# A change to a kernel

A Trainium2 kernel in Tile for eight cores. Each change is traced through the code before it is run; then its result is given, and at the end why.

## The inputs

From the reference program:

~~~python
kernel_name = 'mk_adj_resnorm_d2_adj_r2_be95af'
~~~

The reference program's inputs, by name, type and shape, before any split over the cores:

~~~text
x: bfloat16 [64, 128, 384]
adj: bfloat16 [64, 128, 128]
L0_gnn_W_left: bfloat16 [2, 384, 384]
L0_gnn_W_right: bfloat16 [2, 384, 384]
L0_gnn_W_lin: bfloat16 [2, 384, 384]
L0_gnn_b_lin: bfloat16 [2, 384]
L0_gnn_ln_a: bfloat16 [2, 384]
L0_gnn_ln_b: bfloat16 [2, 384]
L1_gnn_Wq: bfloat16 [384, 384]
L1_gnn_Wk: bfloat16 [384, 384]
L1_gnn_Wv: bfloat16 [384, 384]
L1_gnn_bv: bfloat16 [384]
L1_gnn_Wo: bfloat16 [384, 384]
L1_gnn_bo: bfloat16 [384]
~~~

## The kernel

This version passes the check below.

~~~python
import math
from contextlib import ExitStack
from concourse import mybir
import concourse.tile as tile
from concourse.libnrt import PhysicalAddress, get_dma_mask_from_physical, logical_to_physical_core_id
BF = mybir.dt.bfloat16
F32 = mybir.dt.float32
AF = mybir.ActivationFunctionType
OP = mybir.AluOpType
CORES = ("core_a", "core_b", "hbm")
H = 384
NB = 8
SIZES = (1, 1, 1, 1, 1, 1, 1, 1)
NS = len(SIZES)
FIRST = [sum(SIZES[:s]) for s in range(NS)]
TEMPER_INV = float(1.0 / (384.0 ** 0.5))
SCALE = float(384.0 ** -0.5)
BESSEL = float((384.0 / 383.0) ** 0.5)
LOGK = -22.0
KS = float(math.exp(LOGK))
LAT = {"PE": 197.0, "ACT": 155.0, "DVE": 135.0, "POOL": 85.0, "SP": 0.0}
STAGGER = 4000.000000
BANKS = {"b": 8}
BIAS = {"DVE": 200.000000, "POOL": 300.000000}
def input_shard_spec():
    return {"x": (CORES, None, None), "adj": (CORES, None, None)}
class Task:
    __slots__ = ("eng", "fn", "deps", "acq", "rel", "s", "succ", "cp", "ndep", "ready", "idx")
    def __init__(self, eng, fn, deps, acq, rel, s, ready, idx):
        self.eng, self.fn, self.acq, self.rel, self.s, self.ready, self.idx = eng, fn, acq, rel, s, ready, idx
        self.deps = [d for d in deps if d is not None]
        self.succ, self.cp, self.ndep = [], 0.0, len(self.deps)
        for d in self.deps:
            d.succ.append(self)
class Plan:
    def __init__(self):
        self.tasks = []
    def add(self, eng, fn, deps=(), acq=None, rel=None, s=0, ready=0.0):
        t = Task(eng if isinstance(eng, dict) else dict([eng]), fn, deps, acq, rel, s, ready, len(self.tasks))
        self.tasks.append(t)
        return t
    def run(self):
        for t in reversed(self.tasks):
            t.cp = min(t.eng.values()) + max([d.cp for d in t.succ], default=0.0) + max(LAT[e] for e in t.eng)
        free = {}
        slots = {k: [0.0] * n for k, n in BANKS.items()}
        pending = [t for t in self.tasks if t.ndep == 0]
        left = len(self.tasks)
        while left:
            best = None
            for t in pending:
                ready = t.ready
                if t.acq:
                    have = sorted(slots[t.acq[0]])
                    if len(have) < t.acq[1]:
                        continue
                    ready = max(ready, have[t.acq[1] - 1])
                e, d = min(t.eng.items(), key=lambda q: max(ready, free.get(q[0], 0.0)) + q[1] + BIAS.get(q[0], 0.0))
                st = max([ready] + list(free.values())) if e == "ALL" else max(ready, free.get(e, 0.0))
                key = (st, -(t.cp - t.s), t.idx)
                if best is None or key < best[0]:
                    best = (key, t, e, st, d)
            assert best is not None, "the banks are all held"
            _, t, e, st, d = best
            pending.remove(t)
            left -= 1
            if t.acq:
                have = sorted(slots[t.acq[0]])
                slots[t.acq[0]] = have[t.acq[1]:]
            end = st + d
            if e == "ALL":
                for g in ("PE", "ACT", "DVE", "POOL"):
                    free[g] = end
            else:
                free[e] = end
            if t.rel:
                slots[t.rel[0]] += [end + LAT[e]] * t.rel[1]
            if t.fn is not None:
                t.fn(e)
            for c in t.succ:
                c.ndep -= 1
                c.ready = max(c.ready, end + (LAT[e] if e != "PE" or "PE" not in c.eng else 0.0))
                if c.ndep == 0:
                    pending.append(c)
        return max(free.values())
def mm(n, k=1):
    return k * (0.515 * n + 3.0)
def act(n, ptr=0, sb=False):
    return 0.833 * n + (92.0 if sb else 50.0) + 93.0 * ptr
def dve(n, x=1.0):
    return 1.04 * n / x + 65.0
def kernel(tc: tile.TileContext, ins: dict, outs: list) -> None:
    nc = tc.nc
    out = outs[0]
    V, S, G, PE = nc.vector, nc.scalar, nc.gpsimd, nc.tensor
    plan = Plan()
    add = plan.add
    with ExitStack() as es:
        cst = es.enter_context(tc.sbuf_pool(name="cst", bufs=1))
        big = es.enter_context(tc.sbuf_pool(name="big", bufs=1))
        wk = es.enter_context(tc.sbuf_pool(name="wk", bufs=4))
        sm = es.enter_context(tc.sbuf_pool(name="sm", bufs=8))
        ps = es.enter_context(tc.psum_pool(name="ps", bufs=8))
        def bank(shape, dt=F32):
            return ps.tile(shape, dt, name="bk", tag="b", bufs=8)
        x_sb = cst.tile([128, NB, H], BF, name="x_sb")
        adj_sb = cst.tile([128, NB, 128], BF, name="adj_sb")
        w = {}
        at = {}
        xin = ins["x"].rearrange("b p f -> p b f")
        ain = ins["adj"].rearrange("b p f -> p b f")
        clock = [1280.0]
        def arrive(key, busy):
            clock[0] += busy
            at[key] = clock[0] + 1000.0
        def span(s):
            return slice(FIRST[s], FIRST[s] + SIZES[s])
        def load_w(key, src, eng):
            w[key] = cst.tile([128, 3, H], BF, name="w_" + key)
            eng.dma_start(out=w[key][:], in_=src.rearrange("(c p) h -> p c h", p=128))
            arrive(key, 880)
        def load_bc(key, src, eng):
            w[key] = cst.tile([128, H], BF, name="w_" + key)
            eng.dma_start(out=w[key][:], in_=src.rearrange("(o f) -> o f", o=1).broadcast_to([128, H]))
            arrive(key, 380)
        def load_col(key, dst, src):
            nc.sync.dma_start(out=dst, in_=src.rearrange("(c p) -> p c", p=128), allow_slow_non_contiguous=True)
            arrive(key, 280)
        def load_x(s, eng):
            eng.dma_start(out=x_sb[:, span(s)], in_=xin[:, span(s)])
            arrive("x%d" % s, 295 * SIZES[s])
        def per_stream(name, shape):
            return [big.tile(shape(SIZES[s]), BF, name="%s%d" % (name, s)) for s in range(NS)]
        hl = per_stream("hl", lambda g: [128, g, H + 1])
        vv = per_stream("vv", lambda g: [128, g, 12, 33])
        hT = per_stream("hT", lambda g: [128, 3, g * 128])
        gT = per_stream("gT", lambda g: [128, 3, 2, g * 128])
        qk = per_stream("qk", lambda g: [128, 3, 2, g * 128])
        adjT = per_stream("adjT", lambda g: [128, g, 128])
        M2 = per_stream("M2", lambda g: [128, g, 2, 128])
        EA = per_stream("EA", lambda g: [128, g, 128])
        x1 = per_stream("x1", lambda g: [128, g, H])
        sends = per_stream("sd", lambda g: [128, g, H])
        wT = {}
        def load_wT(key, src):
            wT[key] = cst.tile([128, 3, H], BF, name="wT_" + key)
            nc.sync.dma_start_transpose(out=wT[key][:], in_=src[:, :])
            arrive("T" + key, 1250)
        def load_xT(s):
            nc.sync.dma_start_transpose(out=hT[s][:], in_=ins["x"][span(s)].rearrange("b p f -> (b p) f"))
            arrive("xT%d" % s, 400 * SIZES[s])
        def load_adjT(s):
            nc.sync.dma_start_transpose(out=adjT[s][:].rearrange("p b n -> p (b n)"), in_=ins["adj"][span(s)].rearrange("b p f -> (b p) f"))
            arrive("aT%d" % s, 150 + 125 * SIZES[s])
        abT = cst.tile([128, 2, 3], BF, name="abT")
        bvT = cst.tile([128, 3], BF, name="bvT")
        def load_adj(s):
            nc.sync.dma_start(out=adj_sb[:, span(s)], in_=ain[:, span(s)])
            arrive("adj%d" % s, 110 + 180 * SIZES[s])
            load_adjT(s)
        load_xT(0)
        load_w("L0", ins["L0_gnn_W_left"][0], nc.scalar)
        load_w("R0", ins["L0_gnn_W_right"][0], nc.scalar)
        load_adj(0)
        load_wT("N0", ins["L0_gnn_W_lin"][0])
        load_bc("bl0", ins["L0_gnn_b_lin"][0], nc.sync)
        load_xT(1)
        load_adj(1)
        load_col("aT", abT[:, 0], ins["L0_gnn_ln_a"][0])
        load_col("bT", abT[:, 1], ins["L0_gnn_ln_b"][0])
        load_w("L1", ins["L0_gnn_W_left"][1], nc.sync)
        load_xT(2)
        load_adj(2)
        load_w("R1", ins["L0_gnn_W_right"][1], nc.sync)
        load_wT("N1", ins["L0_gnn_W_lin"][1])
        for s in range(3, NS):
            load_xT(s)
            load_adj(s)
        load_bc("bl1", ins["L0_gnn_b_lin"][1], nc.sync)
        load_bc("a1", ins["L0_gnn_ln_a"][1], nc.sync)
        load_bc("b1", ins["L0_gnn_ln_b"][1], nc.sync)
        load_x(0, nc.sync)
        for k, n in (("q", "Wq"), ("k", "Wk"), ("v", "Wv"), ("o", "Wo")):
            load_wT(k, ins["L1_gnn_" + n])
        load_col("bv", bvT[:], ins["L1_gnn_bv"])
        load_bc("bo", ins["L1_gnn_bo"], nc.sync)
        for s in range(1, NS):
            load_x(s, nc.sync)
        ident = cst.tile([128, 128], BF, name="ident")
        G.memset(ident[:], 1.0)
        heat = bank([128, 128])
        for _ in range(30):
            PE.matmul(heat[:], lhsT=ident[:], rhs=ident[:], start=True, stop=True)
        G.affine_select(out=ident[:], in_=ident[:], compare_op=OP.is_equal, fill=0.0, base=0, pattern=[[-1, 128]], channel_multiplier=1)
        half = cst.tile([128, 2], F32, name="half")
        nhalf = cst.tile([128, 2], F32, name="nhalf")
        G.memset(half[:], 0.5)
        logk = cst.tile([128, 1], F32, name="logk")
        G.memset(logk[:], LOGK)
        G.memset(nhalf[:], -0.5)
        abF = cst.tile([128, 2, 3], F32, name="abF")
        for s in range(NS):
            G.memset(hl[s][:, :, H:H + 1], 1.0)
            G.memset(vv[s][:, :, :, 32:33], 1.0)
        def copy(e, o, i):
            if e == "ACT":
                S.copy(out=o, in_=i)
            elif e == "DVE":
                V.tensor_copy(out=o, in_=i)
            else:
                G.tensor_copy(out=o, in_=i)
        ab_t = add(("DVE", 70), lambda e: V.tensor_copy(out=abF[:], in_=abT[:]), ready=at["bT"])
        nb1 = cst.tile([128, H], BF, name="nb1")
        nb1_t = add(("DVE", 170), lambda e: V.tensor_scalar(out=nb1[:], in0=w["b1"][:], scalar1=-1.0, scalar2=None, op0=OP.mult), ready=at["b1"])
        bob = {}
        def bo_pe(e):
            rep = wk.tile([128, 3, 128], BF, name="rep", bufs=1)
            V.tensor_copy(out=rep[:], in_=bvT[:].rearrange("p (c o) -> p c o", o=1).broadcast_to([128, 3, 128]))
            bob["p"] = p = bank([128, H])
            for c in range(3):
                PE.matmul(p[:], lhsT=rep[:, c, :], rhs=wT["o"][:, c, :], start=(c == 0), stop=(c == 2))
        bo_p = add(("PE", mm(H, 3)), bo_pe, acq=("b", 1), ready=max(at["bo"], at["To"]))
        bo_t = add(("DVE", dve(H)), lambda e: V.tensor_tensor(out=w["bo"][:], in0=bob["p"][:], in1=w["bo"][:], op=OP.add), [bo_p], rel=("b", 1))
        def tok_transpose(s, src_fn, deps, evac, ready=0.0):
            box = {}
            def pe(e):
                box["t"] = t = bank([128, 3, SIZES[s] * 128], BF)
                for c in range(3):
                    for b in range(SIZES[s]):
                        PE.transpose(t[:, c, b * 128:(b + 1) * 128], src_fn(b, c), ident[:])
            p = add(("PE", mm(128, 3 * SIZES[s])), pe, deps, acq=("b", 1), s=FIRST[s] * STAGGER, ready=ready)
            return evac(box, p)
        def stream(s):
            GB = SIZES[s]
            TOK = GB * 128
            bs = range(GB)
            T = lambda eng, fn, deps=(), **k: add(eng, fn, deps, s=FIRST[s] * STAGGER, **k)
            ht = []
            htr = at["xT%d" % s]
            m0 = T(("POOL", 90 + 130 * GB), lambda e: G.affine_select(out=M2[s][:, :, 0, :], in_=adjT[s][:], compare_op=OP.is_ge, fill=0.0, base=0, pattern=[[0, GB], [-1, 128]], channel_multiplier=1), ready=at["aT%d" % s])
            m1 = T(("POOL", 90 + 130 * GB), lambda e: G.affine_select(out=M2[s][:, :, 1, :], in_=adj_sb[:, span(s), :], compare_op=OP.is_gt, fill=0.0, base=0, pattern=[[0, GB], [1, 128]], channel_multiplier=-1), ready=at["adj%d" % s])
            xb_t = [T(("POOL", 866), lambda e, b=b: G.tensor_tensor(out=x_sb[:, FIRST[s] + b, :], in0=x_sb[:, FIRST[s] + b, :], in1=w["b1"][:], op=OP.add), ready=max(at["b1"], at["x%d" % s])) for b in bs]
            for l in range(2):
                gt = []
                for hc in range(3):
                    box = {}
                    def g_pe(e, hc=hc, box=box, l=l):
                        box["p"] = p = bank([128, 2, TOK])
                        for side, key in enumerate(("L%d" % l, "R%d" % l)):
                            for oc in range(3):
                                PE.matmul(p[:, side], lhsT=w[key][:, oc, hc * 128:(hc + 1) * 128], rhs=hT[s][:, oc, :], start=(oc == 0), stop=(oc == 2))
                    p = T(("PE", mm(TOK, 6)), g_pe, ht, acq=("b", 1), ready=max(at["R%d" % l], htr))
                    gt.append(T({"ACT": act(2 * TOK), "DVE": dve(2 * TOK)}, lambda e, hc=hc, box=box: copy(e, gT[s][:, hc], box["p"][:]), [p], rel=("b", 1)))
                hlt = []
                for b in bs:
                    box = {}
                    def h_pe(e, b=b, box=box, l=l):
                        box["p"] = p = bank([128, H])
                        for hc in range(3):
                            PE.matmul(p[:], lhsT=hT[s][:, hc, b * 128:(b + 1) * 128], rhs=wT["N%d" % l][:, hc, :], start=(hc == 0), stop=(hc == 2))
                    p = T(("PE", mm(H, 3)), h_pe, ht, acq=("b", 1), ready=max(at["TN%d" % l], htr))
                    hlt.append(T(("DVE", dve(H)), lambda e, b=b, box=box, l=l: V.tensor_tensor(out=hl[s][:, b, 0:H], in0=box["p"][:], in1=w["bl%d" % l][:], op=OP.add), [p], rel=("b", 1), ready=at["bl%d" % l]))
                st = {}
                def u_pe(e, st=st):
                    st["u"] = up = bank([128, GB, 2, 128])
                    for b in bs:
                        for hc in range(3):
                            PE.matmul(up[:, b], lhsT=hT[s][:, hc, b * 128:(b + 1) * 128], rhs=gT[s][:, hc, :, b * 128:(b + 1) * 128], start=(hc == 0), stop=(hc == 2))
                def prod(e, st=st):
                    st["prod"] = t = wk.tile([128, GB, 2, 128], BF, name="prod")
                    V.tensor_tensor(out=t[:], in0=st["u"][:], in1=M2[s][:], op=OP.mult)
                def usum(e, st=st):
                    st["us"] = t = wk.tile([128, GB, 128], BF, name="us")
                    eng = V if e == "DVE" else G
                    eng.tensor_tensor(out=t[:], in0=st["prod"][:, :, 0, :], in1=st["prod"][:, :, 1, :], op=OP.add)
                def uexp(e, st=st):
                    st["ex"] = t = wk.tile([128, GB, 128], BF, name="ex")
                    S.activation(out=t[:], in_=st["us"][:], func=AF.Exp, scale=TEMPER_INV, bias=logk[:])
                def emul(e, st=st):
                    st["eT"] = t = wk.tile([128, GB, 128], BF, name="eT")
                    eng = V if e == "DVE" else G
                    eng.tensor_tensor(out=t[:], in0=st["ex"][:], in1=adjT[s][:], op=OP.mult)
                p = T(("PE", mm(256, 3 * GB)), u_pe, gt + ht, acq=("b", 1))
                p = T(("DVE", dve(2 * TOK)), prod, [p, m0, m1], rel=("b", 1))
                p = T({"DVE": dve(TOK, 2), "POOL": 90 + 2.08 * TOK}, usum, [p])
                p = T(("ACT", act(TOK, 1, True)), uexp, [p])
                et = T({"DVE": dve(TOK, 2), "POOL": 90 + 2.08 * TOK}, emul, [p])
                st["mv"], st["den"], st["c"], st["z"] = [None], [None], [None] * GB, [None] * GB
                ln = []
                for b in bs:
                    def c_pe(e, b=b, st=st):
                        st["c"][b] = c = bank([128, H + 1])
                        PE.matmul(c[:], lhsT=st["eT"][:, b, :], rhs=hl[s][:, b, :], start=True, stop=True)
                    def c_st(e, b=b, st=st):
                        if st["mv"][0] is None:
                            st["mv"][0] = sm.tile([128, GB, 2], F32, name="mv")
                            st["den"][0] = sm.tile([128, GB], F32, name="den")
                        c = st["c"][b]
                        q = sm.tile([128, 6], F32, name="st")
                        V.bn_stats(out=q[:], in_=c[:, 0:H])
                        V.bn_aggr(out=st["mv"][0][:, b, :], in_=q[:])
                        V.tensor_scalar(out=st["den"][0][:, b:b + 1], in0=c[:, H:H + 1], scalar1=1e-10 * KS, scalar2=1e-3, op0=OP.add, op1=OP.mult)
                    p = T(("PE", mm(H)), c_pe, [et, hlt[b]], acq=("b", 1))
                    ln.append(T(("DVE", 732), c_st, [p]))
                def powr(e, st=st):
                    st["sd"] = t = sm.tile([128, GB], F32, name="sdv")
                    G.tensor_tensor(out=t[:], in0=st["mv"][0][:, :, 1], in1=half[:, 0:GB], op=OP.pow)
                def small(e, st=st):
                    rr = sm.tile([128, GB], F32, name="rr")
                    V.scalar_tensor_tensor(out=rr[:], in0=st["sd"][:], scalar=BESSEL, in1=st["den"][0][:], op0=OP.mult, op1=OP.add)
                    st["r"] = r = sm.tile([128, GB], F32, name="r")
                    V.reciprocal(out=r[:], in_=rr[:])
                    st["nb"] = nb = sm.tile([128, GB], F32, name="nb")
                    V.scalar_tensor_tensor(out=nb[:], in0=st["mv"][0][:, :, 0], scalar=-1.0, in1=r[:], op0=OP.mult, op1=OP.mult)
                p = T(("POOL", 345 + 160 * GB), powr, ln)
                p = T(("DVE", 477), small, [p])
                zt = []
                for b in bs:
                    def zf(e, b=b, st=st):
                        st["z"][b] = z = wk.tile([128, H], BF, name="z", bufs=10)
                        if e == "ACT":
                            S.activation(out=z[:], in_=st["c"][b][:, 0:H], func=AF.Identity, scale=st["r"][:, b:b + 1], bias=st["nb"][:, b:b + 1])
                        else:
                            V.tensor_scalar(out=z[:], in0=st["c"][b][:, 0:H], scalar1=st["r"][:, b:b + 1], scalar2=st["nb"][:, b:b + 1], op0=OP.mult, op1=OP.add)
                    zt.append(T({"ACT": act(H, 2), "DVE": 585}, zf, [p], rel=("b", 1)))
                if l == 0:
                    def relu(box, p):
                        r = []
                        for c in range(3):
                            r.append(T(("ACT", act(TOK, 2)), lambda e, c=c: S.activation(out=hT[s][:, c, :], in_=box["t"][:, c, :], func=AF.Relu, scale=abF[:, 0, c:c + 1], bias=abF[:, 1, c:c + 1]), [p, ab_t], rel=("b", 1) if c == 2 else None))
                        return r
                    ht = tok_transpose(s, lambda b, c, st=st: st["z"][b][:, c * 128:(c + 1) * 128], zt, relu)
            xs = [x_sb[:, FIRST[s] + b, :] for b in bs]
            ea = T(("ACT", act(TOK, 0, True)), lambda e: S.activation(out=EA[s][:], in_=adjT[s][:], func=AF.Exp), ready=at["aT%d" % s])
            f = {"mv": [None]}
            ln = []
            for b in bs:
                z = lambda b=b, st=st: st["z"][b]
                def m1f(e, z=z):
                    (V if e == "DVE" else G).tensor_tensor(out=z()[:], in0=z()[:], in1=w["a1"][:], op=OP.mult)
                def a1f(e, z=z):
                    V.tensor_tensor(out=z()[:], in0=z()[:], in1=nb1[:], op=OP.max)
                def resid(e, z=z, b=b):
                    (V if e == "DVE" else G).tensor_tensor(out=xs[b], in0=z()[:], in1=xs[b], op=OP.add)
                def stats(e, b=b):
                    if f["mv"][0] is None:
                        f["mv"][0] = sm.tile([128, GB, 2], F32, name="mvx")
                    q = sm.tile([128, 6], F32, name="st")
                    V.bn_stats(out=q[:], in_=xs[b])
                    V.bn_aggr(out=f["mv"][0][:, b, :], in_=q[:])
                p = T({"DVE": dve(H, 2), "POOL": 866}, m1f, [zt[b]], ready=at["b1"])
                p = T(("DVE", dve(H, 2)), a1f, [p, nb1_t])
                p = T({"DVE": dve(H, 2), "POOL": 866}, resid, [p, xb_t[b]])
                ln.append(T(("DVE", 671), stats, [p]))
            def pw(e):
                f["r"] = r = sm.tile([128, GB], F32, name="rx")
                G.tensor_scalar(out=r[:], in0=f["mv"][0][:, :, 1], scalar1=1e-5, scalar2=None, op0=OP.add)
                G.tensor_tensor(out=r[:], in0=r[:], in1=nhalf[:, 0:GB], op=OP.pow)
            p = T(("POOL", 740 + 160 * GB), pw, ln)
            x1t = []
            for b in bs:
                x1t.append(T({"DVE": 290}, lambda e, b=b: (V if e == "DVE" else G).tensor_scalar(out=x1[s][:, b, :], in0=xs[b], scalar1=f["mv"][0][:, b, 0:1], scalar2=f["r"][:, b:b + 1], op0=OP.subtract, op1=OP.mult), [p]))
            trp = []
            def ev(box, p):
                trp.append(p)
                return [T({"DVE": dve(3 * TOK, 2), "ACT": act(3 * TOK)}, lambda e: copy(e, hT[s][:], box["t"][:]), [p], rel=("b", 1))]
            ht = tok_transpose(s, lambda b, c: x1[s][:, b, c * 128:(c + 1) * 128], x1t, ev)
            x1b = [T({"POOL": 866, "DVE": dve(H, 2)}, lambda e, b=b: (V if e == "DVE" else G).tensor_tensor(out=x1[s][:, b, :], in0=x1[s][:, b, :], in1=w["bo"][:], op=OP.add), [trp[0], bo_t]) for b in bs]
            qkt = []
            for c in range(3):
                box = {}
                def qk_pe(e, c=c, box=box):
                    box["p"] = p = bank([128, 2, TOK])
                    for i, key in enumerate("qk"):
                        for hc in range(3):
                            PE.matmul(p[:, i], lhsT=wT[key][:, hc, c * 128:(c + 1) * 128], rhs=hT[s][:, hc, :], start=(hc == 0), stop=(hc == 2))
                p = T(("PE", mm(TOK, 6)), qk_pe, ht, acq=("b", 1), ready=at["Tk"])
                qkt.append(T({"ACT": act(2 * TOK), "DVE": dve(2 * TOK)}, lambda e, c=c, box=box: copy(e, qk[s][:, c], box["p"][:]), [p], rel=("b", 1)))
            vt = []
            for b in bs:
                box = {}
                def v_pe(e, b=b, box=box):
                    box["p"] = p = bank([128, 12, 32])
                    for hc in range(3):
                        PE.matmul(p[:], lhsT=hT[s][:, hc, b * 128:(b + 1) * 128], rhs=wT["v"][:, hc, :], start=(hc == 0), stop=(hc == 2))
                p = T(("PE", mm(H, 3)), v_pe, ht, acq=("b", 1), ready=at["Tv"])
                vt.append(T({"ACT": act(H), "DVE": dve(H)}, lambda e, b=b, box=box: copy(e, vv[s][:, b, :, 0:32], box["p"][:]), [p], rel=("b", 1)))
            fin = [attn(s, b, qkt, vt[b], ea, x1b[b]) for b in bs]
            if s == 0:
                fin.append(T(("POOL", 100), lambda e: meet(), qkt))
            T(("SP", 100), lambda e: send(s), fin)
        def attn(s, b, qkt, vt, ea, x1b):
            T = lambda eng, fn, deps=(), **k: add(eng, fn, deps, s=(FIRST[s] + b) * STAGGER, **k)
            tk = slice(b * 128, (b + 1) * 128)
            d = {}
            def s_pe(e):
                d["banks"] = banks = [bank([128, 3, 128]) for _ in range(4)]
                for c in range(3):
                    for j in range(4):
                        pr = slice(32 * j, 32 * j + 32)
                        PE.matmul(banks[j][:, c, :], lhsT=qk[s][pr, c, 1, tk], rhs=qk[s][pr, c, 0, tk], start=True, stop=True)
            sp = T(("PE", 420), s_pe, qkt, acq=("b", 4))
            pt = []
            for j in range(4):
                def ex(e, j=j):
                    if "P" not in d:
                        d["P"] = wk.tile([128, 4, 3, 128], BF, name="P")
                    S.activation(out=d["P"][:, j], in_=d["banks"][j][:], func=AF.Exp, scale=SCALE)
                pt.append(T(("ACT", act(H)), ex, [sp], rel=("b", 1)))
            pmt = []
            for j in (0, 2):
                def pm(e, j=j):
                    Pf = d["P"][:, j:j + 2].rearrange("p j c n -> p (j c) n")
                    V.tensor_tensor(out=Pf, in0=Pf, in1=EA[s][:, b, :].rearrange("p (o n) -> p o n", o=1).broadcast_to([128, 6, 128]), op=OP.mult)
                pmt.append(T(("DVE", 467), pm, pt[j:j + 2] + [ea]))
            def pv(e):
                d["o"] = o = bank([128, 12, 33])
                for c in range(3):
                    for j in range(4):
                        h = c * 4 + j
                        PE.matmul(o[:, h, :], lhsT=d["P"][:, j, c, :], rhs=vv[s][:, b, h, :], start=True, stop=True)
            p = T(("PE", 310), pv, pmt + [vt], acq=("b", 1))
            def nrm(e):
                rs = sm.tile([128, 12, 1], F32, name="rs")
                V.reciprocal(out=rs[:], in_=d["o"][:, :, 32:33])
                d["on"] = o = wk.tile([128, 12, 32], BF, name="o")
                V.tensor_tensor(out=o[:], in0=d["o"][:, :, 0:32], in1=rs[:].broadcast_to([128, 12, 32]), op=OP.mult)
            p = T(("DVE", 736), nrm, [p], rel=("b", 1))
            def tr(e):
                d["t"] = t = bank([128, 3, 128], BF)
                of = d["on"][:].rearrange("p h d -> p (h d)")
                for c in range(3):
                    PE.transpose(t[:, c, :], of[:, c * 128:(c + 1) * 128], ident[:])
            p = T(("PE", mm(128, 3)), tr, [p], acq=("b", 1))
            def oc(e):
                d["oT"] = o = wk.tile([128, 3, 128], BF, name="oT")
                copy(e, o[:], d["t"][:])
            p = T({"DVE": dve(H, 2), "ACT": act(H)}, oc, [p], rel=("b", 1))
            def wo(e):
                d["y"] = y = bank([128, H])
                PE.matmul(y[:], lhsT=ident[:], rhs=x1[s][:, b, :], start=True, stop=False)
                for c in range(3):
                    PE.matmul(y[:], lhsT=d["oT"][:, c, :], rhs=wT["o"][:, c, :], start=False, stop=(c == 2))
            p = T(("PE", mm(H, 4)), wo, [p, x1b], acq=("b", 1))
            def st(e):
                d["mv"] = mv = sm.tile([128, 2], F32, name="mvy")
                q = sm.tile([128, 6], F32, name="st")
                V.bn_stats(out=q[:], in_=d["y"][:])
                V.bn_aggr(out=mv[:], in_=q[:])
            p = T(("DVE", 667), st, [p])
            def pw(e):
                d["r"] = r = sm.tile([128, 1], F32, name="ry")
                G.tensor_scalar(out=r[:], in0=d["mv"][:, 1:2], scalar1=1e-5, scalar2=None, op0=OP.add)
                G.tensor_tensor(out=r[:], in0=r[:], in1=nhalf[:, 0:1], op=OP.pow)
                d["nb"] = nb = sm.tile([128, 1], F32, name="nby")
                G.tensor_scalar(out=nb[:], in0=d["mv"][:, 0:1], scalar1=r[:], scalar2=-1.0, op0=OP.mult, op1=OP.mult)
            p = T(("POOL", 950), pw, [p])
            def yf(e):
                if e == "ACT":
                    S.activation(out=sends[s][:, b, :], in_=d["y"][:], func=AF.Identity, scale=d["r"][:], bias=d["nb"][:])
                else:
                    V.tensor_scalar(out=sends[s][:, b, :], in0=d["y"][:], scalar1=d["mv"][:, 0:1], scalar2=d["r"][:], op0=OP.subtract, op1=OP.mult)
            return T({"DVE": 585, "ACT": act(H, 2)}, yf, [p], rel=("b", 1))
        groups = [list(range(8))]
        o4 = out.rearrange("(r b) p f -> p r b f", r=8)
        rvs = [big.tile([128, 8, g * H], BF, name="rv%d" % s) for s, g in enumerate(SIZES)]
        chan = {}
        def meet():
            chan["cc"] = chan["late"].enter_context(tc.collective(replica_groups=groups, shared_outs=[t[:] for t in rvs], sems=len(rvs)))
        def send(s):
            rv, mine = rvs[s], sends[s]
            cc, sem = chan["cc"], chan["cc"].sems[s]
            for arm in tc.SwitchCoreId([mybir.EngineType.Pool, mybir.EngineType.SP], n=128):
                rank = arm.logical % 8
                phys = lambda r: logical_to_physical_core_id(arm.logical - rank + r, arm.node_id_4, trn_type="TRN2")
                if rank:
                    pa = PhysicalAddress.from_phys(phys(0), node_id=arm.node_id_4)
                    cc.remote_dma(rv[:, rank], mine[:].rearrange("p b f -> p (b f)"), remote_sem=sem, pid=pa.pnc, routing_id=pa.rid, dma_engine_mask=get_dma_mask_from_physical(arm.pa.phys, phys(0)))
                else:
                    cc.wait_entry_barrier(synchronizes=[rv[:]])
                    cc.wait_inc(sem, sum(bin(get_dma_mask_from_physical(phys(r), arm.pa.phys)).count("1") for r in range(1, 8)), acquire=[rv[:]])
                    nc.sync.dma_start(out=o4[:, 0, span(s), :], in_=mine[:])
                    for r in (1, 4):
                        q = 3 if r == 1 else 4
                        if SIZES[s] == 1:
                            nc.sync.dma_start(out=o4[:, r:r + q, FIRST[s], :], in_=rv[:, r:r + q])
                        else:
                            for k in range(r, r + q):
                                nc.sync.dma_start(out=o4[:, k, span(s), :], in_=rv[:, k].rearrange("p (b f) -> p b f", f=H))
        for s in range(NS):
            stream(s)
        ET = mybir.EngineType
        with tc.manual_schedule(engines={ET.PE, ET.Activation, ET.DVE, ET.Pool}):
            with ExitStack() as late:
                chan["late"] = late
                plan.run()
~~~

## The check

Each version is built for the chip and then run in the instruction-level simulator with its race detector on. The run must end, and the outputs must be finite and agree with the reference within bounds. A version can fail by a data race, a semaphore race, a deadlock, NaN or inf, wrong values, a read of memory that it has not written, or a refusal by the build. The simulator fills memory that was never written with NaN and refuses most reads of bytes that still belong to an earlier tile. Tile gives a tile its slot at its first write; tiles of one tag take their slots in the order in which the code first writes them, while other ready work may be reordered; a deadlock over slots is found when the kernel is built. The race detector takes semaphore waits and drains, with what follows from them, as order. Queue order serves between TensorE's matmuls and transposes, except in the row-tile case below; on another engine it does not order a compute instruction's write after an earlier compute instruction's read, whatever the distance. It also counts as data races, when nothing orders them, two engines on one PSUM bank and 32-partition quadrant, reads included; two matmuls from different row tiles of one tiling mode into one bank and quadrant; and two Pool instructions in which different Q7 cores both read or both write the same 16 partitions, the cores being counted from each operand's start partition. A wait on an engine's compute instruction covers its earlier compute instructions. Most reads of SBUF or PSUM bytes last written under another tensor's name are refused, padding included.

## Change 1, to the kernel above

~~~diff
--- before.py
+++ after.py
@@ -10,18 +10,21 @@
 CORES = ("core_a", "core_b", "hbm")
 H = 384
 NB = 8
-SIZES = (1, 1, 1, 1, 1, 1, 1, 1)
+SIZES = (1,) * 8
 NS = len(SIZES)
+CHECKS = ((0, 1, 2), (3, 4, 5), (6,), (7,))
+SAFE = (1e-24, 1e24)
+SAFE_ADJ = 20.0
 FIRST = [sum(SIZES[:s]) for s in range(NS)]
 TEMPER_INV = float(1.0 / (384.0 ** 0.5))
 SCALE = float(384.0 ** -0.5)
 BESSEL = float((384.0 / 383.0) ** 0.5)
 LOGK = -22.0
 KS = float(math.exp(LOGK))
-LAT = {"PE": 197.0, "ACT": 155.0, "DVE": 135.0, "POOL": 85.0, "SP": 0.0}
-STAGGER = 4000.000000
+LAT = {"ALL": 0.0, "PE": 197.0, "ACT": 155.0, "DVE": 135.0, "POOL": 85.0, "SP": 0.0}
+STAGGER = 2000.0
 BANKS = {"b": 8}
-BIAS = {"DVE": 200.000000, "POOL": 300.000000}
+BIAS = {"DVE": 400.0, "POOL": 0.0}
 def input_shard_spec():
     return {"x": (CORES, None, None), "adj": (CORES, None, None)}
 class Task:
@@ -70,7 +73,7 @@
             end = st + d
             if e == "ALL":
                 for g in ("PE", "ACT", "DVE", "POOL"):
-                    free[g] = end
+                    free[g] = max(t.ready, free.get(g, 0.0)) + d
             else:
                 free[e] = end
             if t.rel:
@@ -115,6 +118,9 @@
             at[key] = clock[0] + 1000.0
         def span(s):
             return slice(FIRST[s], FIRST[s] + SIZES[s])
+        def after(key, b0, b1):
+            for b in range(b0, b1):
+                at["%s%d" % (key, b)] = clock[0] + 1000.0
         def load_w(key, src, eng):
             w[key] = cst.tile([128, 3, H], BF, name="w_" + key)
             eng.dma_start(out=w[key][:], in_=src.rearrange("(c p) h -> p c h", p=128))
@@ -126,9 +132,11 @@
         def load_col(key, dst, src):
             nc.sync.dma_start(out=dst, in_=src.rearrange("(c p) -> p c", p=128), allow_slow_non_contiguous=True)
             arrive(key, 280)
-        def load_x(s, eng):
-            eng.dma_start(out=x_sb[:, span(s)], in_=xin[:, span(s)])
-            arrive("x%d" % s, 295 * SIZES[s])
+        def load_x(b0, b1):
+            nc.sync.dma_start(out=x_sb[:, b0:b1], in_=xin[:, b0:b1])
+            for b in range(b0, b1):
+                arrive("x%d" % b, 300)
+            after("x", b0, b1)
         def per_stream(name, shape):
             return [big.tile(shape(SIZES[s]), BF, name="%s%d" % (name, s)) for s in range(NS)]
         hl = per_stream("hl", lambda g: [128, g, H + 1])
@@ -136,9 +144,10 @@
         hT = per_stream("hT", lambda g: [128, 3, g * 128])
         gT = per_stream("gT", lambda g: [128, 3, 2, g * 128])
         qk = per_stream("qk", lambda g: [128, 3, 2, g * 128])
-        adjT = per_stream("adjT", lambda g: [128, g, 128])
-        M2 = per_stream("M2", lambda g: [128, g, 2, 128])
-        EA = per_stream("EA", lambda g: [128, g, 128])
+        xT = cst.tile([128, 3, NB * 128], BF, name="xT")
+        adjT = cst.tile([128, NB, 128], BF, name="adjT")
+        M2 = cst.tile([128, NB, 2, 128], BF, name="M2")
+        EA = cst.tile([128, NB, 128], BF, name="EA")
         x1 = per_stream("x1", lambda g: [128, g, H])
         sends = per_stream("sd", lambda g: [128, g, H])
         wT = {}
@@ -146,46 +155,46 @@
             wT[key] = cst.tile([128, 3, H], BF, name="wT_" + key)
             nc.sync.dma_start_transpose(out=wT[key][:], in_=src[:, :])
             arrive("T" + key, 1250)
-        def load_xT(s):
-            nc.sync.dma_start_transpose(out=hT[s][:], in_=ins["x"][span(s)].rearrange("b p f -> (b p) f"))
-            arrive("xT%d" % s, 400 * SIZES[s])
-        def load_adjT(s):
-            nc.sync.dma_start_transpose(out=adjT[s][:].rearrange("p b n -> p (b n)"), in_=ins["adj"][span(s)].rearrange("b p f -> (b p) f"))
-            arrive("aT%d" % s, 150 + 125 * SIZES[s])
+        def load_xT(b0, b1):
+            nc.sync.dma_start_transpose(out=xT[:, :, b0 * 128:b1 * 128], in_=ins["x"][b0:b1].rearrange("b p f -> (b p) f"))
+            arrive("xT", 110 + 336 * (b1 - b0))
+            after("xT", b0, b1)
+        groups_a = ((0, 2), (2, 4), (4, 8))
+        def load_adj(g):
+            b0, b1 = groups_a[g]
+            nc.sync.dma_start_transpose(out=adjT[:, b0:b1].rearrange("p b n -> p (b n)"), in_=ins["adj"][b0:b1].rearrange("b p f -> (b p) f"))
+            arrive("aT%d" % g, 110 + 112 * (b1 - b0))
+            nc.sync.dma_start(out=adj_sb[:, b0:b1], in_=ain[:, b0:b1])
+            arrive("adj%d" % g, 182 * (b1 - b0))
         abT = cst.tile([128, 2, 3], BF, name="abT")
         bvT = cst.tile([128, 3], BF, name="bvT")
-        def load_adj(s):
-            nc.sync.dma_start(out=adj_sb[:, span(s)], in_=ain[:, span(s)])
-            arrive("adj%d" % s, 110 + 180 * SIZES[s])
-            load_adjT(s)
-        load_xT(0)
+        load_xT(0, 1)
         load_w("L0", ins["L0_gnn_W_left"][0], nc.scalar)
         load_w("R0", ins["L0_gnn_W_right"][0], nc.scalar)
         load_adj(0)
+        load_xT(1, 3)
         load_wT("N0", ins["L0_gnn_W_lin"][0])
         load_bc("bl0", ins["L0_gnn_b_lin"][0], nc.sync)
-        load_xT(1)
         load_adj(1)
+        load_xT(3, 8)
+        load_adj(2)
         load_col("aT", abT[:, 0], ins["L0_gnn_ln_a"][0])
         load_col("bT", abT[:, 1], ins["L0_gnn_ln_b"][0])
         load_w("L1", ins["L0_gnn_W_left"][1], nc.sync)
-        load_xT(2)
-        load_adj(2)
         load_w("R1", ins["L0_gnn_W_right"][1], nc.sync)
         load_wT("N1", ins["L0_gnn_W_lin"][1])
-        for s in range(3, NS):
-            load_xT(s)
-            load_adj(s)
         load_bc("bl1", ins["L0_gnn_b_lin"][1], nc.sync)
         load_bc("a1", ins["L0_gnn_ln_a"][1], nc.sync)
         load_bc("b1", ins["L0_gnn_ln_b"][1], nc.sync)
-        load_x(0, nc.sync)
-        for k, n in (("q", "Wq"), ("k", "Wk"), ("v", "Wv"), ("o", "Wo")):
-            load_wT(k, ins["L1_gnn_" + n])
+        load_x(0, 2)
+        load_wT("q", ins["L1_gnn_Wq"])
+        load_wT("k", ins["L1_gnn_Wk"])
+        load_x(2, 8)
+        load_wT("v", ins["L1_gnn_Wv"])
+        load_wT("o", ins["L1_gnn_Wo"])
         load_col("bv", bvT[:], ins["L1_gnn_bv"])
         load_bc("bo", ins["L1_gnn_bo"], nc.sync)
-        for s in range(1, NS):
-            load_x(s, nc.sync)
+        load_bc("bvr", ins["L1_gnn_bv"], nc.sync)
         ident = cst.tile([128, 128], BF, name="ident")
         G.memset(ident[:], 1.0)
         heat = bank([128, 128])
@@ -230,16 +239,25 @@
                         PE.transpose(t[:, c, b * 128:(b + 1) * 128], src_fn(b, c), ident[:])
             p = add(("PE", mm(128, 3 * SIZES[s])), pe, deps, acq=("b", 1), s=FIRST[s] * STAGGER, ready=ready)
             return evac(box, p)
+        masks = []
+        for g, (b0, b1) in enumerate(groups_a):
+            n = (b1 - b0) * 128
+            bb = slice(b0, b1)
+            m0 = add(("POOL", 110 + 0.95 * n), lambda e, bb=bb, b0=b0, b1=b1: G.affine_select(out=M2[:, bb, 0, :], in_=adjT[:, bb], compare_op=OP.is_ge, fill=0.0, base=0, pattern=[[0, b1 - b0], [-1, 128]], channel_multiplier=1), ready=at["aT%d" % g])
+            m1 = add(("POOL", 110 + 0.95 * n), lambda e, bb=bb, b0=b0, b1=b1: G.affine_select(out=M2[:, bb, 1, :], in_=adj_sb[:, bb], compare_op=OP.is_gt, fill=0.0, base=0, pattern=[[0, b1 - b0], [1, 128]], channel_multiplier=-1), ready=at["adj%d" % g])
+            ea = add(("ACT", act(n, 0, True)), lambda e, bb=bb: S.activation(out=EA[:, bb], in_=adjT[:, bb], func=AF.Exp), s=12000.0, ready=at["aT%d" % g])
+            masks.append((m0, m1, ea))
         def stream(s):
             GB = SIZES[s]
             TOK = GB * 128
             bs = range(GB)
             T = lambda eng, fn, deps=(), **k: add(eng, fn, deps, s=FIRST[s] * STAGGER, **k)
             ht = []
-            htr = at["xT%d" % s]
-            m0 = T(("POOL", 90 + 130 * GB), lambda e: G.affine_select(out=M2[s][:, :, 0, :], in_=adjT[s][:], compare_op=OP.is_ge, fill=0.0, base=0, pattern=[[0, GB], [-1, 128]], channel_multiplier=1), ready=at["aT%d" % s])
-            m1 = T(("POOL", 90 + 130 * GB), lambda e: G.affine_select(out=M2[s][:, :, 1, :], in_=adj_sb[:, span(s), :], compare_op=OP.is_gt, fill=0.0, base=0, pattern=[[0, GB], [1, 128]], channel_multiplier=-1), ready=at["adj%d" % s])
-            xb_t = [T(("POOL", 866), lambda e, b=b: G.tensor_tensor(out=x_sb[:, FIRST[s] + b, :], in0=x_sb[:, FIRST[s] + b, :], in1=w["b1"][:], op=OP.add), ready=max(at["b1"], at["x%d" % s])) for b in bs]
+            htr = max(at["xT%d" % b] for b in range(FIRST[s], FIRST[s] + SIZES[s]))
+            m0, m1, ea = masks[[g for g, (b0, b1) in enumerate(groups_a) if b0 <= FIRST[s] < b1][0]]
+            xb_t = [T(("POOL", 866), lambda e, b=b: G.tensor_tensor(out=x_sb[:, FIRST[s] + b, :], in0=x_sb[:, FIRST[s] + b, :], in1=w["b1"][:], op=OP.add), ready=max(at["b1"], at["x%d" % (FIRST[s] + b)])) for b in bs]
+            tok0 = slice(FIRST[s] * 128, (FIRST[s] + GB) * 128)
+            hsrc = lambda l: xT[:, :, tok0] if l == 0 else hT[s][:]
             for l in range(2):
                 gt = []
                 for hc in range(3):
@@ -248,7 +266,7 @@
                         box["p"] = p = bank([128, 2, TOK])
                         for side, key in enumerate(("L%d" % l, "R%d" % l)):
                             for oc in range(3):
-                                PE.matmul(p[:, side], lhsT=w[key][:, oc, hc * 128:(hc + 1) * 128], rhs=hT[s][:, oc, :], start=(oc == 0), stop=(oc == 2))
+                                PE.matmul(p[:, side], lhsT=w[key][:, oc, hc * 128:(hc + 1) * 128], rhs=hsrc(l)[:, oc, :], start=(oc == 0), stop=(oc == 2))
                     p = T(("PE", mm(TOK, 6)), g_pe, ht, acq=("b", 1), ready=max(at["R%d" % l], htr))
                     gt.append(T({"ACT": act(2 * TOK), "DVE": dve(2 * TOK)}, lambda e, hc=hc, box=box: copy(e, gT[s][:, hc], box["p"][:]), [p], rel=("b", 1)))
                 hlt = []
@@ -257,18 +275,18 @@
                     def h_pe(e, b=b, box=box, l=l):
                         box["p"] = p = bank([128, H])
                         for hc in range(3):
-                            PE.matmul(p[:], lhsT=hT[s][:, hc, b * 128:(b + 1) * 128], rhs=wT["N%d" % l][:, hc, :], start=(hc == 0), stop=(hc == 2))
+                            PE.matmul(p[:], lhsT=hsrc(l)[:, hc, b * 128:(b + 1) * 128], rhs=wT["N%d" % l][:, hc, :], start=(hc == 0), stop=(hc == 2))
                     p = T(("PE", mm(H, 3)), h_pe, ht, acq=("b", 1), ready=max(at["TN%d" % l], htr))
                     hlt.append(T(("DVE", dve(H)), lambda e, b=b, box=box, l=l: V.tensor_tensor(out=hl[s][:, b, 0:H], in0=box["p"][:], in1=w["bl%d" % l][:], op=OP.add), [p], rel=("b", 1), ready=at["bl%d" % l]))
                 st = {}
-                def u_pe(e, st=st):
+                def u_pe(e, st=st, l=l):
                     st["u"] = up = bank([128, GB, 2, 128])
                     for b in bs:
                         for hc in range(3):
-                            PE.matmul(up[:, b], lhsT=hT[s][:, hc, b * 128:(b + 1) * 128], rhs=gT[s][:, hc, :, b * 128:(b + 1) * 128], start=(hc == 0), stop=(hc == 2))
+                            PE.matmul(up[:, b], lhsT=hsrc(l)[:, hc, b * 128:(b + 1) * 128], rhs=gT[s][:, hc, :, b * 128:(b + 1) * 128], start=(hc == 0), stop=(hc == 2))
                 def prod(e, st=st):
                     st["prod"] = t = wk.tile([128, GB, 2, 128], BF, name="prod")
-                    V.tensor_tensor(out=t[:], in0=st["u"][:], in1=M2[s][:], op=OP.mult)
+                    V.tensor_tensor(out=t[:], in0=st["u"][:], in1=M2[:, span(s)], op=OP.mult)
                 def usum(e, st=st):
                     st["us"] = t = wk.tile([128, GB, 128], BF, name="us")
                     eng = V if e == "DVE" else G
@@ -279,7 +297,7 @@
                 def emul(e, st=st):
                     st["eT"] = t = wk.tile([128, GB, 128], BF, name="eT")
                     eng = V if e == "DVE" else G
-                    eng.tensor_tensor(out=t[:], in0=st["ex"][:], in1=adjT[s][:], op=OP.mult)
+                    eng.tensor_tensor(out=t[:], in0=st["ex"][:], in1=adjT[:, span(s)], op=OP.mult)
                 p = T(("PE", mm(256, 3 * GB)), u_pe, gt + ht, acq=("b", 1))
                 p = T(("DVE", dve(2 * TOK)), prod, [p, m0, m1], rel=("b", 1))
                 p = T({"DVE": dve(TOK, 2), "POOL": 90 + 2.08 * TOK}, usum, [p])
@@ -331,7 +349,6 @@
                         return r
                     ht = tok_transpose(s, lambda b, c, st=st: st["z"][b][:, c * 128:(c + 1) * 128], zt, relu)
             xs = [x_sb[:, FIRST[s] + b, :] for b in bs]
-            ea = T(("ACT", act(TOK, 0, True)), lambda e: S.activation(out=EA[s][:], in_=adjT[s][:], func=AF.Exp), ready=at["aT%d" % s])
             f = {"mv": [None]}
             ln = []
             for b in bs:
@@ -385,10 +402,12 @@
                         PE.matmul(p[:], lhsT=hT[s][:, hc, b * 128:(b + 1) * 128], rhs=wT["v"][:, hc, :], start=(hc == 0), stop=(hc == 2))
                 p = T(("PE", mm(H, 3)), v_pe, ht, acq=("b", 1), ready=at["Tv"])
                 vt.append(T({"ACT": act(H), "DVE": dve(H)}, lambda e, b=b, box=box: copy(e, vv[s][:, b, :, 0:32], box["p"][:]), [p], rel=("b", 1)))
-            fin = [attn(s, b, qkt, vt[b], ea, x1b[b]) for b in bs]
+            held.append(attn(s, 0, qkt, vt[0], ea, x1b[0]))
             if s == 0:
-                fin.append(T(("POOL", 100), lambda e: meet(), qkt))
-            T(("SP", 100), lambda e: send(s), fin)
+                T(("POOL", 100), lambda e: meet(), qkt)
+            for group in CHECKS:
+                if group[-1] == s:
+                    check(group)
         def attn(s, b, qkt, vt, ea, x1b):
             T = lambda eng, fn, deps=(), **k: add(eng, fn, deps, s=(FIRST[s] + b) * STAGGER, **k)
             tk = slice(b * 128, (b + 1) * 128)
@@ -411,7 +430,7 @@
             for j in (0, 2):
                 def pm(e, j=j):
                     Pf = d["P"][:, j:j + 2].rearrange("p j c n -> p (j c) n")
-                    V.tensor_tensor(out=Pf, in0=Pf, in1=EA[s][:, b, :].rearrange("p (o n) -> p o n", o=1).broadcast_to([128, 6, 128]), op=OP.mult)
+                    V.tensor_tensor(out=Pf, in0=Pf, in1=EA[:, FIRST[s] + b, :].rearrange("p (o n) -> p o n", o=1).broadcast_to([128, 6, 128]), op=OP.mult)
                 pmt.append(T(("DVE", 467), pm, pt[j:j + 2] + [ea]))
             def pv(e):
                 d["o"] = o = bank([128, 12, 33])
@@ -421,11 +440,11 @@
                         PE.matmul(o[:, h, :], lhsT=d["P"][:, j, c, :], rhs=vv[s][:, b, h, :], start=True, stop=True)
             p = T(("PE", 310), pv, pmt + [vt], acq=("b", 1))
             def nrm(e):
-                rs = sm.tile([128, 12, 1], F32, name="rs")
-                V.reciprocal(out=rs[:], in_=d["o"][:, :, 32:33])
+                rs = RS[:, s].rearrange("p (h o) -> p h o", o=1)
+                V.reciprocal(out=rs, in_=d["o"][:, :, 32:33])
                 d["on"] = o = wk.tile([128, 12, 32], BF, name="o")
-                V.tensor_tensor(out=o[:], in0=d["o"][:, :, 0:32], in1=rs[:].broadcast_to([128, 12, 32]), op=OP.mult)
-            p = T(("DVE", 736), nrm, [p], rel=("b", 1))
+                V.tensor_tensor(out=o[:], in0=d["o"][:, :, 0:32], in1=rs.broadcast_to([128, 12, 32]), op=OP.mult)
+            p = nt = T(("DVE", 736), nrm, [p], rel=("b", 1))
             def tr(e):
                 d["t"] = t = bank([128, 3, 128], BF)
                 of = d["on"][:].rearrange("p h d -> p (h d)")
@@ -460,7 +479,115 @@
                     S.activation(out=sends[s][:, b, :], in_=d["y"][:], func=AF.Identity, scale=d["r"][:], bias=d["nb"][:])
                 else:
                     V.tensor_scalar(out=sends[s][:, b, :], in0=d["y"][:], scalar1=d["mv"][:, 0:1], scalar2=d["r"][:], op0=OP.subtract, op1=OP.mult)
-            return T({"DVE": 585, "ACT": act(H, 2)}, yf, [p], rel=("b", 1))
+            return nt, T({"DVE": 585, "ACT": act(H, 2)}, yf, [p], rel=("b", 1))
+        held = []
+        RS = cst.tile([128, NB, 12], F32, name="RS")
+        ones = cst.tile([128, 1], BF, name="ones")
+        G.memset(ones[:], 1.0)
+        amax = cst.tile([128, 1], F32, name="amax")
+        def adj_range(e):
+            V.tensor_reduce(out=amax[:], in_=adj_sb[:].rearrange("p b n -> p (b n)"), axis=mybir.AxisListType.X, op=OP.max, apply_absolute_value=True)
+            V.tensor_scalar(out=amax[:], in0=amax[:], scalar1=SAFE_ADJ, scalar2=None, op0=OP.is_le)
+        adj_ok = add(("DVE", 1300), adj_range, s=20000.0, ready=at["adj%d" % (len(groups_a) - 1)])
+        def check(group):
+            T = lambda eng, fn, deps=(), **k: add(eng, fn, deps, s=FIRST[group[-1]] * STAGGER - 3000.0, **k)
+            d = {}
+            def test(e):
+                r = RS[:, group[0]:group[-1] + 1].rearrange("p b h -> p (b h)")
+                t = sm.tile([128, 12 * len(group)], F32, name="ok")
+                V.tensor_scalar(out=t[:], in0=r, scalar1=SAFE[0], scalar2=amax[:], op0=OP.is_ge, op1=OP.mult)
+                V.scalar_tensor_tensor(out=t[:], in0=r, scalar=SAFE[1], in1=t[:], op0=OP.is_le, op1=OP.mult)
+                V.scalar_tensor_tensor(out=t[:], in0=r, scalar=1.0 / 128.0, in1=t[:], op0=OP.not_equal, op1=OP.mult)
+                d["g"] = g = sm.tile([128, 1], BF, name="okmin")
+                V.tensor_reduce(out=g[:], in_=t[:], axis=mybir.AxisListType.X, op=OP.min)
+            def total(e):
+                d["p"] = p = bank([1, 1])
+                PE.matmul(p[:], lhsT=d["g"][:], rhs=ones[:], start=True, stop=True)
+            def flag(e):
+                d["f"] = f = sm.tile([1, 1], mybir.dt.int32, name="flag")
+                V.tensor_scalar(out=f[:], in0=d["p"][:], scalar1=127.5, scalar2=None, op0=OP.is_lt)
+            def guard(e):
+                v = nc.values_load(d["f"][0:1, 0:1], min_val=0, max_val=1)
+                fb["p"] = bank([128, 3, 128])
+                fb["t"] = bank([128, 3, 128], BF)
+                fb["y"] = bank([128, H])
+                with tc.If(v == 1):
+                    for s in group:
+                        exact(s)
+                for s in group:
+                    send(s)
+            p = T(("DVE", 500), test, [held[s][0] for s in group] + [adj_ok])
+            p = T(("PE", 30), total, [p], acq=("b", 1))
+            p = T(("DVE", 80), flag, [p], rel=("b", 1))
+            T(("ALL", 700), guard, [p] + [held[s][1] for s in group], acq=("b", 3), rel=("b", 3))
+        fb = {
+            "o": cst.tile([128, 12, 32], BF, name="fb_o"),
+            "a": cst.tile([128, 3, 128], F32, name="fb_a"),
+            "e": cst.tile([128, 3, 128], BF, name="fb_e"),
+            "x": cst.tile([128, 3, 128], BF, name="fb_x"),
+            "b": cst.tile([128, 3, 32], BF, name="fb_b"),
+            "s": [cst.tile([128, 3], F32, name="fb_s%d" % i) for i in range(5)],
+            "mv": cst.tile([128, 2], F32, name="fb_mv"),
+            "st": cst.tile([128, 6], F32, name="fb_st"),
+            "r": cst.tile([128, 1], F32, name="fb_r"),
+        }
+        def exact(s):
+            X = mybir.AxisListType.X
+            o = fb["o"]
+            ov = o[:].rearrange("p (c j) d -> p c j d", j=4)
+            bvv = w["bvr"][:].rearrange("p (c j d) -> p c j d", j=4, d=32)
+            wide = lambda t, n: t[:].rearrange("p (c o) -> p c o", o=1).broadcast_to([128, 3, n])
+            for j in range(4):
+                pr = slice(32 * j, 32 * j + 32)
+                p = fb["p"]
+                for c in range(3):
+                    PE.matmul(p[:, c, :], lhsT=qk[s][pr, c, 0, :], rhs=qk[s][pr, c, 1, :], start=True, stop=True)
+                a = fb["a"]
+                V.scalar_tensor_tensor(out=a[:], in0=p[:], scalar=SCALE, in1=adj_sb[:, s:s + 1, :].broadcast_to([128, 3, 128]), op0=OP.mult, op1=OP.add)
+                mx, mn, pad, sm_, r = fb["s"]
+                V.tensor_reduce(out=mx[:], in_=a[:], axis=X, op=OP.max)
+                V.tensor_reduce(out=mn[:], in_=a[:], axis=X, op=OP.min)
+                V.tensor_scalar(out=pad[:], in0=mx[:], scalar1=0.0, scalar2=None, op0=OP.is_equal)
+                V.scalar_tensor_tensor(out=pad[:], in0=mn[:], scalar=0.0, in1=pad[:], op0=OP.is_equal, op1=OP.mult)
+                V.tensor_tensor(out=a[:], in0=a[:], in1=wide(mx, 128), op=OP.subtract)
+                pe = fb["e"]
+                S.activation(out=pe[:], in_=a[:], func=AF.Exp)
+                V.tensor_reduce(out=sm_[:], in_=pe[:], axis=X, op=OP.add)
+                V.reciprocal(out=r[:], in_=sm_[:])
+                V.scalar_tensor_tensor(out=mn[:], in0=pad[:], scalar=-1.0, in1=r[:], op0=OP.mult, op1=OP.mult)
+                V.tensor_tensor(out=r[:], in0=r[:], in1=mn[:], op=OP.add)
+                V.tensor_tensor(out=pe[:], in0=pe[:], in1=wide(r, 128), op=OP.mult)
+                t = fb["t"]
+                for c in range(3):
+                    PE.transpose(t[:, c, :], pe[:, c, :], ident[:])
+                et = fb["x"]
+                S.copy(out=et[:], in_=t[:])
+                q = fb["y"][:, 0:96].rearrange("p (c d) -> p c d", d=32)
+                for c in range(3):
+                    PE.matmul(q[:, c], lhsT=et[:, c, :], rhs=vv[s][:, 0, c * 4 + j, 0:32], start=True, stop=True)
+                pb = fb["b"]
+                V.tensor_tensor(out=pb[:], in0=bvv[:, :, j, :], in1=wide(pad, 32), op=OP.mult)
+                V.tensor_tensor(out=ov[:, :, j, :], in0=q, in1=pb[:], op=OP.subtract)
+            project(s, o)
+        def project(s, o):
+            t = fb["t"]
+            of = o[:].rearrange("p h d -> p (h d)")
+            for c in range(3):
+                PE.transpose(t[:, c, :], of[:, c * 128:(c + 1) * 128], ident[:])
+            oT = fb["x"]
+            S.copy(out=oT[:], in_=t[:])
+            y = fb["y"]
+            PE.matmul(y[:], lhsT=ident[:], rhs=x1[s][:, 0, :], start=True, stop=False)
+            for c in range(3):
+                PE.matmul(y[:], lhsT=oT[:, c, :], rhs=wT["o"][:, c, :], start=False, stop=(c == 2))
+            mv = fb["mv"]
+            q = fb["st"]
+            V.bn_stats(out=q[:], in_=y[:])
+            V.bn_aggr(out=mv[:], in_=q[:])
+            r = fb["r"]
+            G.tensor_scalar(out=r[:], in0=mv[:, 1:2], scalar1=1e-5, scalar2=None, op0=OP.add)
+            G.tensor_tensor(out=r[:], in0=r[:], in1=nhalf[:, 0:1], op=OP.pow)
+            V.tensor_scalar(out=sends[s][:, 0, :], in0=y[:], scalar1=mv[:, 0:1], scalar2=r[:], op0=OP.subtract, op1=OP.mult)
         groups = [list(range(8))]
         o4 = out.rearrange("(r b) p f -> p r b f", r=8)
         rvs = [big.tile([128, 8, g * H], BF, name="rv%d" % s) for s, g in enumerate(SIZES)]
~~~

### Trace

1. The diff, hunk by hunk.
 - Constants: `SIZES` keeps its value; `CHECKS`, `SAFE` and `SAFE_ADJ` are new; `LAT` gains "ALL"; `STAGGER` and `BIAS` change the plan order.
 - `Plan.run`: an "ALL" task advances each engine's clock separately.
 - Loads: `xT`, `adjT`, `M2` and `EA` become single tiles filled in groups; `load_x` takes ranges; `bvr` is added.
 - `masks`: the two selects and the Exp run per group (0,2), (2,4), (4,8).
 - `stream`: layer 0 reads `xT` through `hsrc`; the per-stream send gives way to `held` and `check`.
 - `attn`: reciprocals go to `RS[:, s]`; the pair `nt` and last task is returned.
 - New: `adj_range`, `check`, `exact`, `project` and the `fb` tiles; three banks of tag "b" per guard; tags "ok", "okmin", "flag".

2. Plan arithmetic. `LAT[e]` is taken for every engine, and "ALL": 0.0 is present. `st = max([ready] + list(free.values()))` and `end = st + d`, while `free` rises by 700 from its own value. These are estimates. Closed.

3. Are all `at` keys set? `load_xT(0, 1)`, `(1, 3)`, `(3, 8)` set xT0 to xT7 through `after`. `load_x(0, 2)` and `(2, 8)` set x0 to x7. Groups give aT0..2 and adj0..2; `adj_ok` uses adj2. The stream's selector picks group 0 for s=0, group 1 for s=3, group 2 for s=7. All exist.

4. Do the transposes cover `xT`? Rows 0:128, 128:384, 384:1024 of the token axis, each [rows, 384] into [128, 3, rows]. A column offset of 128 bf16 is 256 bytes, which is 32-byte aligned, and row counts are multiples of 16. All transposes are still issued from `nc.sync`, so the Trainium skill's two-stream corruption (DMA page) does not arise.

5. Layer 0 and layer 1 sources. `hsrc(0)` is `xT[:, :, tok0]`: 0:128 for s=0, 384:512 for s=3, 896:1024 for s=7. `u_pe` now binds `l=l`; `g_pe` and `h_pe` already do. `hT[s]` is first written by the three Relu chunks c=0,1,2 before layer 1 reads it. The old transpose into it is gone, and no layer-0 read of it remains. Closed.

6. Masks. For g=2, `pattern=[[0, 4], [-1, 128]]` covers 512 elements of `M2[:, 4:8, 0, :]`. `prod` reads `M2[:, span(s)]`, both halves written by m0 and m1. `EA[:, s, :]` comes from `ea`, a dependency of `pm`. All operands are SBUF on Pool, and all start at partition 0, so the cores are the same.

7. `adj_range` reads all of `adj_sb` by DVE, writes `amax`, then compares in place. `adj_sb` is never overwritten. `test` has `adj_ok` as a dependency, so `amax` is written first. One immediate plus one [128,1] pointer scalar is legal.

8. `test` for (0,1,2): r is [128, 36], each of `RS[:, 0..2]` written by `nrm`, the `held[s][0]` dependency. `okmin` is bf16 and takes the minimum of values 0 or 1, exact in bf16. Could a low-precision refusal hit it? It is a min, not a sum; the only reduce with add writes `sm_`, which is F32. The printed lines do not settle the builder's rule for min.

9. `total` multiplies [128,1] by [128,1] into one fp32 PSUM element, value 128 when all pass. `flag` gives 0 or 1 in int32 at partition 0. `values_load` reads it afterwards, and Tile orders that read. Legal.

10. Guard banks. Three banks are acquired by the plan, so at most five others are held in emission order. First writes in `exact` are p (scores), t (transposes), y (q), matching the `bank` order. If the branch is not taken, nothing reads those tiles, and later bank users write before reading. Can the plan jam? `c`, score, `y` and transpose banks are each released by tasks that acquire none, so three become free. Closed.

11. Row tiles in `exact`. For j=0, three K=32 matmuls write one bank from one row tile; for j=1 the row tile differs. Are two row tiles unordered on `fb["p"]`? The DVE read into `a` follows j=0's matmuls, and j=1's matmuls must follow that DVE read. Ordered through the DVE. For j=3 the same holds, then s+1.

12. `exact` operands. Queries are lhsT, so rows are n and columns m; `adj_sb[:, s]` is [n, m], agreeing. DVE adds take one PSUM input: p with `adj_sb`, q with `pb`. A padded row gets r − r = 0 and then −bv, cancelling the bv folded into `w["bo"]`. `bvr` is loaded under its own name. `project` uses `x1` after `x1b`, as `wo` did, and Pool reads only `mv` in SBUF.

13. Does `send` meet an unset `chan["cc"]`? `meet` waits on `qkt` of s=0, ancestors of `held[0]`. At equal start its key is −185 against the guard's 300 (cp 700, s=1000), and its start is never later than the maximum clock. It is emitted first. All eight sends occur: 0-2, 3-5, 6, 7, with the same per-s semaphore and count, after the branch that may rewrite `sends[s]`.

14. SBUF in bytes per partition: per-stream and rv tiles 13120 × 8 = 104960; `cst` about 56128; `wk` 32000; `sm` about 4864. The total is 197952 against about 212,800. Fits.

15. Slots with the new interleaving. `sm` has 8 slots and each stream holds one of each long-lived tag, so 8 suffice. `z` has 10 for 8 streams. `prod`, `us`, `ex`, `eT`, `P`, `o` and `oT` have 4. Could a fifth writer precede a first reader on one in-order engine? The producer-to-reader steps are about 350 ns and the plan emits by earliest start, so a backlog of five looks unlikely. The full order is not hand-computable, so this remains a residual risk.

16. Forecast. No certain fault was met. The riskiest new access is the cross-j reuse of `fb["p"]`, closed by the DVE `scalar_tensor_tensor` that reads it between row tiles. Remaining doubt lies in the 4-slot `wk` tags under the new stagger, and in the build's treatment of the branch and the bf16 min. A pass is expected.

Verdict before the run: it passes the check (chance of passing: 70 in 100).

### Result

The version passed the check.

## Why change 1 passed

A near version deadlocked:

~~~text
concourse.bass_interp.DeadlockException: Deadlock detected!
Tile bk_2169 (needed by I-2167, BassTileConditionalBlock from kernel.py::511) is waiting for a slot of tag 'b' of pool 'ps' (bufs=8); only 1 of that tag's slots is held (by bk_2148), but this control-flow block can't start until as many are free as its body uses.
If the tiles on a line above must be live at the same time, raise bufs= for their tag or give some of them another tag.
Core 0, ins I-2660, BassTileSwitchBlock from kernel.py::586 deadlocked waiting for instruction I-2331, InstTensorScalarPtr from kernel.py::576 to complete in instruction I-2660
[cut]
~~~

From that version to this one (the hunks that bear on the fault; one other is left out):

~~~diff
--- before.py
+++ after.py
@@ -509,4 +509,7 @@
             def guard(e):
                 v = nc.values_load(d["f"][0:1, 0:1], min_val=0, max_val=1)
+                fb["p"] = bank([128, 3, 128])
+                fb["t"] = bank([128, 3, 128], BF)
+                fb["y"] = bank([128, H])
                 with tc.If(v == 1):
                     for s in group:
@@ -517,8 +520,19 @@
             p = T(("PE", 30), total, [p], acq=("b", 1))
             p = T(("DVE", 80), flag, [p], rel=("b", 1))
-            T(("ALL", 700), guard, [p] + [held[s][1] for s in group])
+            T(("ALL", 700), guard, [p] + [held[s][1] for s in group], acq=("b", 3), rel=("b", 3))
+        fb = {
+            "o": cst.tile([128, 12, 32], BF, name="fb_o"),
+            "a": cst.tile([128, 3, 128], F32, name="fb_a"),
+            "e": cst.tile([128, 3, 128], BF, name="fb_e"),
+            "x": cst.tile([128, 3, 128], BF, name="fb_x"),
+            "b": cst.tile([128, 3, 32], BF, name="fb_b"),
+            "s": [cst.tile([128, 3], F32, name="fb_s%d" % i) for i in range(5)],
+            "mv": cst.tile([128, 2], F32, name="fb_mv"),
+            "st": cst.tile([128, 6], F32, name="fb_st"),
+            "r": cst.tile([128, 1], F32, name="fb_r"),
+        }
         def exact(s):
             X = mybir.AxisListType.X
-            o = wk.tile([128, 12, 32], BF, name="o")
+            o = fb["o"]
             ov = o[:].rearrange("p (c j) d -> p c j d", j=4)
             bvv = w["bvr"][:].rearrange("p (c j d) -> p c j d", j=4, d=32)
@@ -526,10 +540,10 @@
             for j in range(4):
                 pr = slice(32 * j, 32 * j + 32)
-                p = bank([128, 3, 128])
+                p = fb["p"]
                 for c in range(3):
                     PE.matmul(p[:, c, :], lhsT=qk[s][pr, c, 0, :], rhs=qk[s][pr, c, 1, :], start=True, stop=True)
-                a = wk.tile([128, 3, 128], F32, name="xa", bufs=2)
+                a = fb["a"]
                 V.scalar_tensor_tensor(out=a[:], in0=p[:], scalar=SCALE, in1=adj_sb[:, s:s + 1, :].broadcast_to([128, 3, 128]), op0=OP.mult, op1=OP.add)
-                mx, mn, pad, sm_, r = [sm.tile([128, 3], F32, name=n) for n in ("xmx", "xmn", "xpad", "xsum", "xr")]
+                mx, mn, pad, sm_, r = fb["s"]
                 V.tensor_reduce(out=mx[:], in_=a[:], axis=X, op=OP.max)
                 V.tensor_reduce(out=mn[:], in_=a[:], axis=X, op=OP.min)
@@ -544,32 +558,32 @@
                 V.tensor_tensor(out=r[:], in0=r[:], in1=mn[:], op=OP.add)
                 V.tensor_tensor(out=pe[:], in0=pe[:], in1=wide(r, 128), op=OP.mult)
-                t = bank([128, 3, 128], BF)
+                t = fb["t"]
                 for c in range(3):
                     PE.transpose(t[:, c, :], pe[:, c, :], ident[:])
-                et = wk.tile([128, 3, 128], BF, name="xt", bufs=2)
+                et = fb["x"]
                 S.copy(out=et[:], in_=t[:])
-                q = bank([128, 3, 32])
-                for c in range(3):
-                    PE.matmul(q[:, c, :], lhsT=et[:, c, :], rhs=vv[s][:, 0, c * 4 + j, 0:32], start=True, stop=True)
-                pb = wk.tile([128, 3, 32], BF, name="xb", bufs=2)
+                q = fb["y"][:, 0:96].rearrange("p (c d) -> p c d", d=32)
+                for c in range(3):
+                    PE.matmul(q[:, c], lhsT=et[:, c, :], rhs=vv[s][:, 0, c * 4 + j, 0:32], start=True, stop=True)
+                pb = fb["b"]
                 V.tensor_tensor(out=pb[:], in0=bvv[:, :, j, :], in1=wide(pad, 32), op=OP.mult)
-                V.tensor_tensor(out=ov[:, :, j, :], in0=q[:], in1=pb[:], op=OP.subtract)
+                V.tensor_tensor(out=ov[:, :, j, :], in0=q, in1=pb[:], op=OP.subtract)
             project(s, o)
         def project(s, o):
-            t = bank([128, 3, 128], BF)
+            t = fb["t"]
             of = o[:].rearrange("p h d -> p (h d)")
             for c in range(3):
                 PE.transpose(t[:, c, :], of[:, c * 128:(c + 1) * 128], ident[:])
-            oT = wk.tile([128, 3, 128], BF, name="oT")
+            oT = fb["x"]
             S.copy(out=oT[:], in_=t[:])
-            y = bank([128, H])
+            y = fb["y"]
             PE.matmul(y[:], lhsT=ident[:], rhs=x1[s][:, 0, :], start=True, stop=False)
             for c in range(3):
                 PE.matmul(y[:], lhsT=oT[:, c, :], rhs=wT["o"][:, c, :], start=False, stop=(c == 2))
-            mv = sm.tile([128, 2], F32, name="mvy")
-            q = sm.tile([128, 6], F32, name="st")
+            mv = fb["mv"]
+            q = fb["st"]
             V.bn_stats(out=q[:], in_=y[:])
             V.bn_aggr(out=mv[:], in_=q[:])
-            r = sm.tile([128, 1], F32, name="ry")
+            r = fb["r"]
             G.tensor_scalar(out=r[:], in0=mv[:, 1:2], scalar1=1e-5, scalar2=None, op0=OP.add)
             G.tensor_tensor(out=r[:], in0=r[:], in1=nhalf[:, 0:1], op=OP.pow)
~~~

The weak place is the fallback under `tc.If(v == 1)`, because it writes PSUM tiles of tag "b". The message gives the rule: the block "can't start until as many are free as its body uses".

In the near version, `exact` and `project` called `bank` inside the body: 3 × 4 + 2 = 14 tiles per stream, 42 for group (0, 1, 2), from `bufs=8`. The guard task had no `acq`, so the plan could emit it while a bank still had a reader to come. The message fits this: only `bk_2148` is held, yet the block waits. The body therefore seems to have needed all eight slots, and the last reader of `bk_2148` likely stood behind the block. The message does not name that reader.

The passing version makes three tiles per guard, `fb["p"]`, `fb["t"]` and `fb["y"]`, and reuses them for every j and s. `acq=("b", 3), rel=("b", 3)` makes the plan emit the guard only when three banks have had their releasing tasks emitted. At most five others are then held, so nothing the block needs waits on later code.

Reuse across row tiles stays ordered: the DVE read of `p` into `a` lies between one j's matmuls and the next.

On a chip. No chip run of this version is shown, and a pass in the simulator leaves that open.

The trace in hindsight. The forecast was right. Step 10 decided it: it counted three banks per guard, at most five held elsewhere, and releasing tasks that acquire none. It did not state that a conditional block waits for all its slots at once.

Step 12, "Pool reads only `mv` in SBUF", is false: Pool also reads `fb["r"]` and `nhalf`, both in SBUF. In the same step, the DVE operation on q with `pb` is a subtract, not an add. Step 2 is wrong that `free` rises "from its own value": the code adds `d` to `max(t.ready, free.get(g, 0.0))`, so an engine whose clock is behind `t.ready` rises from `t.ready`. It also leaves out that the plan sets the order in which the code is emitted, and the slots depend on that order. The byte total 197952 in step 14 and the keys −185 and 300 in step 13 recount correctly.

Step 8 left the bf16 min to the builder and step 15 guessed that a backlog of five is unlikely. The result settles both: the build accepted the min, and the four-slot tags did not deadlock. Step 16 called the `fb["p"]` reuse riskiest, whereas the near run broke on slots.

To carry over. When a fallback is put under a runtime branch, count the pool slots its whole body uses against those that can be free when the block starts. A tile still held then does no harm if the block can do without its slot; if the block needs that slot, check that all the tile's readers and writers are ahead of the block.
